# A change to a kernel

A Trainium2 kernel in raw Bass. Each change is traced through the code before it is run; then its result is given, and at the end why.

## The inputs

The reference program's inputs, by name, type and shape:

~~~text
x: float32 [64, 3, 96, 96]
cls_tok: float32 [1, 1, 192]
L0_tok_W: float32 [192, 768]
L0_tok_b: float32 [192]
L0_attn_W_Q: float32 [12, 192, 64]
L0_attn_b_Q: float32 [12, 64]
L0_attn_W_K: float32 [12, 192, 64]
L0_attn_b_K: float32 [12, 64]
L0_attn_W_V: float32 [12, 192, 64]
L0_attn_b_V: float32 [12, 64]
L0_attn_W_O: float32 [12, 64, 192]
L0_attn_b_O: float32 [192]
L0_ffn_gate_w: float32 [192, 8]
L0_ffn_gate_b: float32 [8]
L0_ffn_w1: float32 [8, 192, 768]
L0_ffn_b1: float32 [8, 768]
L0_ffn_w2: float32 [8, 768, 192]
L0_ffn_b2: float32 [8, 192]
~~~

## The kernel

This version passes the check below. Parts that the changes do not touch are left out, as marked.

~~~python
import concourse.bass as bass
from concourse import mybir
from contextlib import ExitStack
def vit_tower_kernel(nc, x, cls_tok, tok_w, tok_b, w_q, b_q, w_k, b_k, w_v, b_v, w_o, b_o,
                     gate_w, gate_b, w1, b1, w2, b2, out):
    fp32, bf16 = mybir.dt.float32, mybir.dt.bfloat16
    fp32r = mybir.dt.float32r
    i32, u32 = mybir.dt.int32, mybir.dt.uint32
    ALU = mybir.AluOpType
    ACT = mybir.ActivationFunctionType
    AX = mybir.AxisListType
    P = 128
    NI, C, IMG, _ = x.shape
    D, F_IN = tok_w.shape
    KER = 16
    STEP = IMG // KER
    T = STEP * STEP + 1
    H, _, DH = w_q.shape
    HD = H * DH
    E, _, F = w1.shape
# ... lines 21 to 26 left out
    TT = G3 * T
    NT = -(-NI // G3)
    NIT = NT // 2
    NTOK = NI * T
    NPAD = NT * TT
    LAST = NTOK - (NT - 1) * TT
    HC = H // 2
    HB = 4
    NG = H // HB
    KH = F // P
    W2T = 2 * TT
    ROW = D + 2
    REGION = NTOK + P
    NTILE = (2 * NTOK - E) // P + E
# ... lines 41 to 44 left out
    assert NTILE % U == 0 and NT % 2 == 0 and ROWS_A * NI == P
# ... lines 46 to 48 left out
    bqkv_split = nc.dram_tensor("bqkv_split", [2, 3 * HD], fp32).ap()
# ... lines 50 to 52 left out
    with ctx:
        def sb(name, shape, dt=fp32):
            return ctx.enter_context(nc.sbuf_tensor(name, shape, dt))
        def sem(name):
            return ctx.enter_context(nc.semaphore(name))
        bank = [ctx.enter_context(nc.psum_tensor(f"bank{i}", [P, 512], fp32)) for i in range(8)]
        ident = sb("ident", [P, P])
        identb = sb("identb", [TT, TT], bf16)
        mask = sb("mask", [TT, HB * TT], bf16)
        tri = sb("tri", [TT, TT], bf16)
        onesb = sb("onesb", [TT, P], bf16)
        mhalf = sb("mhalf", [P, 1])
        iota8 = sb("iota8", [P, E])
        idtab = sb("idtab", [P, NT])
        tokens = sb("tokens", [P, 2 * E * F])
# ... lines 68 to 72 left out
        assert 4 * NPAD <= 2 * E * F
        wo = sb("wo", [P, HC, D])
        gw0, gw1 = sb("gw0", [P, E]), sb("gw1", [D1 + 1, E])
        w1s = sb("w1s", [P, 2 * E * F])
        xin = [w1s[:, g * C * KER * IMG:(g + 1) * C * KER * IMG] for g in range(2)]
        XE = 2 * C * KER * IMG
        wtok = w1s[:, XE:XE + KF * D].rearrange("p (k d) -> p k d", k=KF)
        tokb, bo = (w1s[:, XE + KF * D + n * D:XE + KF * D + (n + 1) * D] for n in range(2))
        w1a = w1s[:, 0:E * F].rearrange("p (e f) -> p e f", e=E)
        w1b = w1s[:, E * F:2 * E * F].rearrange("p (e f) -> p e f", e=E)
# ... lines 83 to 98 stand in the diff
        w_acc0 = sem("w_acc0")
        const_pool, const_dve = sem("const_pool"), sem("const_dve")
        N_W = 10
        xq_in = [sem(f"xq_in{u}") for u in range(U)]
        with ExitStack() as ca:
            def sba(name, shape, dt=fp32):
                return ca.enter_context(nc.sbuf_tensor(name, shape, dt))
            def sema(name):
# ... lines 107 to 110 left out
            wraw = sba("wraw", [P, 2, 3 * HD])
            maskf = sba("maskf", [TT, HB * TT])
            trif = sba("trif", [TT, TT])
            BW = 3 * HD // 96
# ... lines 115 to 148 left out
            def _(sp):
# ... lines 150 to 165 left out
                for n, w in enumerate((w_q, w_k, w_v)):
                    cols = slice(n * HD, (n + 1) * HD)
                    sp.dma_start(wraw[:, 0, cols].rearrange("c (h e) -> c h e", h=H),
                                  w[:, 0:P, :].rearrange("h c e -> c h e")).then_inc(ld_w, 16)
                    for r in range(2):
                        sp.dma_start(wraw[r * D1:(r + 1) * D1, 1, cols].rearrange("c (h e) -> c h e", h=H),
# ... lines 172 to 203 left out
            def _(act):
                for k in range(KF):
                    act.wait_ge(wt_full, k + 1)
                    nc.scalar.copy(wtok[:, k, :], bank[k][:, 0:D]).then_inc(wt_out, 1)
                for s in range(TILES_A + 3):
                    if s < TILES_A:
# ... lines 210 to 212 left out
                        nc.scalar.copy(pxt[s % 2][:, 0:4, :], bank[2 * (s % 2)][:, :]).then_inc(px_act, 1)
                    if s == 2:
                        act.wait_ge(cls_full, 1)
                        act.wait_ge(const_pool, 5)
                        for part, rows, off in ((XHI, P, 0), (XH1, D1, P), (XHL, D1, P)):
                            last = nc.scalar.copy(xp[0:rows, part, 0:NTOK].rearrange("c (b t) -> c b t", t=T)[:, :, 0],
                                                  bank[7][0:rows, off:off + NI])
                        last.then_inc(xt_out, 1)
                    m = s - 8
                    if 0 <= m < 6:
                        act.wait_ge(ld_w, 16 * N_W)
                        cols = slice(m % 3 * HD, (m % 3 + 1) * HD)
                        nc.scalar.copy(wp[:, (WHI, WHH)[m // 3], cols], wraw[:, m // 3, cols]).then_inc(whi_done, 1)
                    n = s - 3
                    if n >= 0:
                        g, pj = divmod(n, STEP)
                        act.wait_ge(lt_done, n + 1)
                        for part, rows, off in ((XHI, P, 0), (XH1, D1, P), (XHL, D1, P)):
                            last = nc.scalar.copy(columns(n, part, 0, rows),
                                                  bank[6 + n % 2][0:rows, off:off + P].rearrange("c (r b) -> c r b", r=ROWS_A))
                        last.then_inc(xt_out, 1)
                act.wait_ge(bhl_in, 16)
                nc.scalar.copy(wp[D1:D1 + 2, WL1, :], wraw[D1:D1 + 2, 1, :])
                act.wait_ge(w_acc0, 16)
            @block.gpsimd
            def _(pool):
# ... lines 239 to 252 left out
                m4 = maskf[:, :].rearrange("q (h k) -> q h k", h=HB)
                m5 = maskf[:, :].rearrange("q (h b k) -> q h b k", h=HB, b=G3)
                pool.affine_select(out=m4, in_=m4, compare_op=ALU.is_ge, fill=CAUSAL, base=0,
                                   pattern=[[0, HB], [-1, TT]], channel_multiplier=1).then_inc(pool_link, 1)
                pool.wait_ge(pool_link, 4)
                pool.affine_select(out=m5, in_=m5, compare_op=ALU.is_ge, fill=FAR, base=T - 1,
                                   pattern=[[0, HB], [T, G3], [0, T]], channel_multiplier=-1).then_inc(pool_link, 1)
                pool.wait_ge(pool_link, 5)
                pool.affine_select(out=m5, in_=m5, compare_op=ALU.is_ge, fill=FAR, base=0,
                                   pattern=[[0, HB], [-T, G3], [0, T]], channel_multiplier=1).then_inc(pool_link, 1)
# ... lines 263 to 269 left out
                pool.tensor_scalar(ve[2][0:NI, :], mv[2][0:NI, 1:2], EPS, None, ALU.add).then_inc(pool_link, 1)
# ... lines 271 to 273 left out
                pool.tensor_tensor(clsbo[:, :], clsr[:, :], bo[0:NI, :], ALU.add).then_inc(cls_bo, 1)
                for n in range(TILES_A):
                    g, pj = divmod(n, STEP)
                    pool.wait_ge(mv_done, n + 1)
                    pool.tensor_scalar(ve[n % 2][:, :], mv[n % 2][:, 1:2], EPS, None, ALU.add).then_inc(pool_link, 1)
# ... lines 279 to 282 left out
                    pool.tensor_tensor(hbo[g % 2][:, pj, :], hraw[n % 2][:, :], bo[:, :], ALU.add).then_inc(hbo_done, 1)
            @block.vector
            def _(dve):
# ... lines 286 to 304 left out
                def low_tokens(n):
                    dve.wait_ge(xt_out, n + 2)
                    src = bank[6 + n % 2]
                    nc.vector.tensor_tensor(columns(n, XLO, 0, P), src[:, 0:P].rearrange("c (r b) -> c r b", r=ROWS_A),
                                            columns(n, XHI, 0, P).bitcast(fp32), ALU.subtract)
                    nc.vector.tensor_tensor(columns(n, XHL, D1, P), src[0:D1, P:2 * P].rearrange("c (r b) -> c r b", r=ROWS_A),
                                            columns(n, XH1, 0, D1).bitcast(fp32), ALU.subtract).then_inc(xt_low, 1)
                for s in range(TILES_A + 4):
                    if s == 3:
                        dve.wait_ge(xt_out, 1)
                        cls = xp[:, :, 0:NTOK].rearrange("c n (b t) -> c n b t", t=T)[:, :, :, 0]
                        nc.vector.tensor_tensor(cls[:, XLO, :], bank[7][:, 0:NI], cls[:, XHI, :].bitcast(fp32), ALU.subtract)
                        nc.vector.tensor_tensor(cls[D1:P, XHL, :], bank[7][0:D1, P:P + NI],
                                                cls[0:D1, XH1, :].bitcast(fp32), ALU.subtract).then_inc(xt_low, 1)
                    if s == 8:
                        dve.wait_ge(ld_bqkv, 48)
                        link(nc.vector.tensor_copy(bhl[:, 0, :].bitcast(fp32r), braw[:, :]))
                        nc.vector.tensor_tensor(bhl[:, 1, :].bitcast(fp32r), braw[:, :], bhl[:, 0, :], ALU.subtract).then_inc(bhl_done, 1)
                    m = s - 9
                    if 0 <= m < 6:
                        dve.wait_ge(whi_done, m + 1)
                        cols = slice(m % 3 * HD, (m % 3 + 1) * HD)
                        rows = (P, D1)[m // 3]
                        nc.vector.tensor_tensor(wp[0:rows, (WLO, WL1)[m // 3], cols], wraw[0:rows, m // 3, cols],
                                                wp[0:rows, (WHI, WHH)[m // 3], cols].bitcast(fp32), ALU.subtract)
                    if s == 1:
                        dve.wait_ge(cls_rs, 1)
                        dve.wait_ge(cls_mv, 1)
                        nc.vector.tensor_scalar(clsn[:, :], clsr[:, :], mv[2][0:NI, 0:1], rs[2][0:NI, 0:1],
                                                ALU.subtract, ALU.mult).then_inc(cls_xn, 1)
# ... lines 335 to 352 left out
                    if 0 <= n < TILES_A:
# ... lines 354 to 356 left out
                        nc.vector.tensor_scalar(xn[n % 2][:, :], hraw[n % 2][:, :], mv[n % 2][:, 0:1], rs[n % 2][:, 0:1],
                                                ALU.subtract, ALU.mult).then_inc(xn_done, 1)
                    n = s - 1
                    if 0 <= n < TILES_A:
# ... lines 361 to 364 left out
                        nc.vector.tensor_tensor(hraw[n % 2][:, :], bank[4 + n % 2][:, 0:D], tokb[:, :], ALU.add).then_inc(h_done, 1)
# ... lines 366 to 369 left out
            def _(pe):
# ... lines 371 to 376 left out
                for s in range(TILES_A + 3):
                    if s < TILES_A:
# ... lines 379 to 382 left out
                        for k in range(KF):
                            last = nc.tensor.transpose(bank[2 * (s % 2) + k // 4][:, (k % 4) * P:(k % 4 + 1) * P],
                                                       xc[s % 2][:, k * P:(k + 1) * P], ident[:, :])
                        last.then_inc(tr_done, 1)
# ... lines 387 to 391 left out
                    if 0 <= n < TILES_A:
# ... lines 393 to 396 left out
                        for k in range(KF):
                            last = nc.tensor.matmul(bank[4 + n % 2][:, 0:D], pxt[n % 2][:, k, :], wtok[:, k, :],
                                                    start=(k == 0), stop=(k == KF - 1))
                        last.then_inc(emb_done, 1)
                    n = s - 3
                    if n >= 0:
                        pe.wait_ge(xn_done, n + 1)
                        if n >= 1:
# ... lines 405 to 410 stand in the diff
                return cb.enter_context(nc.sbuf_tensor(name, shape, dt))
            def semb(name):
                return cb.enter_context(nc.semaphore(name))
            xs = sbb("xs", [P, 4, W2T], fp32r)
            qk = sbb("qk", [P, HC, 2, W2T])
            vs = [sbb(f"vs{j}", [TT, H, DH]) for j in range(2)]
            pr = [sbb(f"pr{j}", [TT, H, TT]) for j in range(2)]
            mx = [sbb(f"mx{j}", [TT, H]) for j in range(2)]
# ... lines 419 to 424 stand in the diff
            mvb = [sbb(f"mvb{j}", [TT, 2]) for j in range(2)]
            veb = [sbb(f"veb{j}", [TT, 1]) for j in range(2)]
            rsb = [sbb(f"rsb{j}", [TT, 1]) for j in range(2)]
            xr = [[sbb(f"xr{j}{k}", [TT, ROW]) for k in range(2)] for j in range(2)]
            x2t0 = [sbb(f"x2t0{j}", [P, TT]) for j in range(2)]
            x2t1 = [sbb(f"x2t1{j}", [D1 + 1, TT]) for j in range(2)]
            lg = [sbb(f"lg{j}", [TT, E]) for j in range(2)]
            mx8 = [sbb(f"mx8{j}", [TT, 8]) for j in range(2)]
# ... lines 433 to 439 left out
            slf = [sbb(f"slf{j}", [TT, 2]) for j in range(2)]
            sli = [sbb(f"sli{j}", [TT, 2], u32) for j in range(2)]
            b1r = sbb("b1r", [P, E * F // P])
            b1hl = sbb("b1hl", [P, 2, E * F // P])
            padrow = sbb("padrow", [P, ROW])
            padid = sbb("padid", [P, 1], i32)
            cntf, cnti = sbb("cntf", [1, E]), sbb("cnti", [1, E], i32)
            tilef = sbb("tilef", [1, E])
# ... lines 448 to 455 stand in the diff
            full = [semb(f"full{b}") for b in range(8)]
            free = [semb(f"free{b}") for b in range(8)]
            xs_ready, row1_done, p_done = semb("xs_ready"), semb("row1_done"), semb("p_done")
            even_done, scored, sub_done, exp_done = semb("even_done"), semb("scored"), semb("sub_done"), semb("exp_done")
            h2_done, mvb_done, rsb_done, xnb_done = semb("h2_done"), semb("mvb_done"), semb("rsb_done"), semb("xnb_done")
            mask_done, dl_done, el_done = semb("mask_done"), semb("dl_done"), semb("el_done")
            slot_done, row_done = semb("slot_done"), semb("row_done")
            scat = [semb(f"scat{j}") for j in range(2)]
            xr_free = [semb(f"xr_free{j}") for j in range(2)]
            settled = {e.engine: semb(f"settled{n}") for n, e in enumerate((nc.vector, nc.gpsimd))}
            hb_in = [semb(f"hb_in{j}") for j in range(2)]
            acc_w = [semb(f"acc_w{j}") for j in range(2)]
            att_link, tail_link, pool_linkb = semb("att_link"), semb("tail_link"), semb("pool_link_b")
# ... lines 469 to 474 stand in the diff
            POOL_LOW = 3
            def head_of(g, n):
                return 2 * n + g if g < 2 else 2 * HB + n
            def turn(i, jobs, k):
                return i * jobs + k
            block = cb.enter_context(nc.Block())
            @block.sync
            def _(sp):
                def load_hb(i, j, rows=TT):
                    sp.wait_ge(h2_done, i * 2 + (j + 1))
                    sp.dma_start(hb[j][0:rows, :], resid_rows[bass.ds(i * W2T + j * TT, rows), :]).then_inc(hb_in[j], 16)
                def store_h2(i, j, rows=TT):
                    sp.wait_ge(h2_done, i * 2 + (j + 3))
                    sp.dma_start(acc[bass.ds(i * W2T + j * TT, rows), :], h2[j][0:rows, :]).then_inc(acc_w[j], 16)
                for j in range(2):
                    sp.sem_inc(acc_w[j], 1)
# ... lines 491 to 515 left out
                for e in range(E // 2):
                    row = sp.value_load(padtab[0:1, e:e + 1], min_val=e * REGION, max_val=e * REGION + NTOK)
                    sp.dma_start(queue[bass.ds(row, P), :], padrow[:, :]).then_inc(pad_w, 16)
# ... lines 519 to 524 left out
                sp.dma_start(xq[0][:, :], queue[bass.ds(row, P), :]).then_inc(xq_in[0], 16)
# ... lines 526 to 529 left out
            def _(pool):
                def copy_tokens(i):
                    nc.gpsimd.tensor_copy(xs[:, :, :], xp[:, :, bass.ds(i * W2T, W2T)]).then_inc(xs_ready, 1)
                def rstd(i, j):
                    pool.wait_ge(mvb_done, i * 2 + (j + 1))
                    settle(pool)
                    nc.gpsimd.tensor_scalar(veb[j][:, :], mvb[j][:, 1:2], EPS, None, ALU.add).then_inc(pool_linkb, 1)
# ... lines 537 to 542 left out
                def row_copies(i, j):
# ... lines 544 to 546 left out
                    for k in range(2):
                        last = nc.gpsimd.tensor_copy(xr[j][k][:, D + 1:D + 2], idtab[0:TT, bass.ds(i * 2 + j, 1)])
                    last.then_inc(row_done, 1)
                def send_rows(i, j, rows=TT):
# ... lines 551 to 553 left out
                    for k in range(2):
                        nc.gpsimd.indirect_dma_start(
                            out=queue[:, :], out_offset=bass.IndirectOffsetOnAxis(sli[j][0:rows, k:k + 1], 0),
                            in_=xr[j][k][0:rows, :], in_offset=None,
                            bounds_check=(E + 1) * REGION - 1, oob_is_err=True).then_inc(scat[j], 16)
                def low_a(e):
                    pool.wait_ge(hia_done, e + 1)
                    w = w1al[:, e * F:(e + 1) * F]
                    nc.gpsimd.tensor_tensor(w, w1a[:, e, :], w1ah[:, e * F:(e + 1) * F].bitcast(fp32), ALU.subtract)
                def rows_left(i, j):
                    pool.wait_ge(scat[j], i * 32 + 32)
                    pool.sem_inc(xr_free[j], 1)
# ... lines 566 to 580 left out
                for j in range(2):
                    pool.sem_inc(xr_free[j], 1)
                pool.iota(tii[:, :], pattern=[[1, NTILE]], base=0, channel_multiplier=0).then_inc(iotas, 1)
# ... lines 584 to 602 left out
            def _(act):
                def drain(i, b, jobs, k, dst, src):
                    act.wait_ge(full[b], turn(i, jobs, k))
                    nc.scalar.copy(dst, src).then_inc(free[b], 1)
                def qk_out(i, n):
                    drain(i, n % 2, PROJ_JOBS, n // 2 + 1, qk[:, n, :, :].rearrange("p a t -> p (a t)"),
                          bank[n % 2][:, 0:2 * W2T])
                def v_out(i, j):
                    for b in range(2):
                        drain(i, b, PROJ_JOBS, 4 + j, vs[j][:, b * H // 2:(b + 1) * H // 2, 0:DH],
                              bank[b][0:TT, 0:HD // 2].rearrange("p (h e) -> p h e", e=DH))
                def probs(i, j):
                    act.wait_ge(sub_done, i * 2 + (j + 2))
                    nc.scalar.activation(pr[j][:, :, :], pr[j][:, :, :], ACT.Exp, scale=DH ** -0.5).then_inc(exp_done, 1)
                def pt_out(i, b, k, g):
                    drain(i, b, ROT_JOBS, k, pt[g][:, :, :].rearrange("p h k -> p (h k)"), bank[b][0:TT, 0:HB * TT])
                def zt_out(i, b, k, j, c0, n):
                    drain(i, b, ROT_JOBS, k, zt[j][:, c0:c0 + n, :].rearrange("p c t -> p (c t)"), bank[b][:, 0:n * TT])
                def x2_out(i, k, j):
                    act.wait_ge(full[7], turn(i, TAIL_JOBS, k))
                    nc.scalar.copy(x2t0[j][:, :], bank[7][:, 0:TT])
                    nc.scalar.copy(x2t1[j][0:D1, :], bank[7][0:D1, TT:2 * TT]).then_inc(free[7], 1)
                def gate_exp(i, j):
                    act.wait_ge(dl_done, i * 2 + (j + 1))
                    nc.scalar.activation(el[j][:, 0:1], dl[j][:, :], ACT.Exp).then_inc(el_done, 1)
                def high_b(e):
# ... lines 629 to 634 stand in the diff
                    probs(i, 0)
                    v_out(i, 0)
                    v_out(i, 1)
                    then(0)
                    pt_out(i, 5, 1, 0)
                    pt_out(i, 6, 1, 1)
                    fill(i + 1, 0)
                    pt_out(i, 5, 2, 2)
# ... lines 643 to 663 left out
                for b in range(2):
                    act.sem_inc(free[b], 1)
                for n in range(HC):
# ... lines 667 to 671 left out
                def then(n):
                    if n == 0:
                        act.dma_start(w2s[:, :, :, :], w2.rearrange("e (k p) d -> p e k d", p=P)).then_inc(ld_w2, 16)
# ... lines 675 to 677 left out
                        high_a(0)
                    else:
                        for e in range(1, 5):
                            high_a(e)
                body(NIT - 1, fill=lambda i, n: high_b(n), then=then)
                x2_out(NIT - 1, 1, 0)
                high_a(5)
                high_a(6)
# ... lines 686 to 697 stand in the diff
                ATT_LINKS, TAIL_LINKS = 6, 16
                count = {"att": 0, "tail": 0}
                def link_att(i, ins):
                    count["att"] += 1
                    ins.then_inc(att_link, 1)
                    dve.wait_ge(att_link, i * ATT_LINKS + count["att"])
                def link_tail(i, ins):
                    count["tail"] += 1
                    ins.then_inc(tail_link, 1)
                    dve.wait_ge(tail_link, i * TAIL_LINKS + count["tail"])
                def sub_max(i, j):
                    dve.wait_ge(scored, i * 2 + (j + 1))
                    for g in range(NG):
                        sv = bank[2 + g][0:TT, 0:HB * TT].rearrange("q (h k) -> q h k", h=HB)
                        last = nc.vector.reduce_max(mx[j][:, g * HB:(g + 1) * HB], sv, AX.X)
                    link_att(i, last)
                    for g in range(NG):
                        sv = bank[2 + g][0:TT, 0:HB * TT].rearrange("q (h k) -> q h k", h=HB)
                        mb = mx[j][:, g * HB:(g + 1) * HB].rearrange("q (h o) -> q h o", o=1).to_broadcast([TT, HB, TT])
                        last = nc.vector.tensor_tensor(pr[j][:, g * HB:(g + 1) * HB, :], sv, mb, ALU.subtract)
                    last.then_inc(sub_done, 1)
                def norm_probs(i, j):
                    dve.wait_ge(exp_done, i * 2 + (j + 1))
                    link_att(i, nc.vector.reduce_sum(rinv[j][:, :], pr[j][:, :, :], AX.X))
                    link_att(i, nc.vector.reciprocal(rinv[j][:, :], rinv[j][:, :]))
                    nc.vector.tensor_tensor(pr[j][:, :, :], pr[j][:, :, :],
                                            rinv[j][:, :].rearrange("q (h o) -> q h o", o=1).to_broadcast([TT, H, TT]),
                                            ALU.mult).then_inc(p_done, 1)
                def o_out(i, b, k, j):
# ... lines 727 to 729 left out
                    nc.vector.tensor_tensor(h2[j][:, :], bank[b][0:TT, 0:D], hb[j][:, :], ALU.add).then_inc(free[b], 1)
# ... lines 731 to 735 left out
                def norm(i, j):
# ... lines 737 to 739 left out
                    nc.vector.tensor_scalar(xr[j][0][:, 0:D], h2[j][:, :], mvb[j][:, 0:1], rsb[j][:, 0:1],
                                            ALU.subtract, ALU.mult).then_inc(xnb_done, 1)
                def route(i, k, j):
# ... lines 743 to 747 left out
                    nc.vector.tensor_tensor(dl[j][:, :], mx8[j][:, 1:2], mx8[j][:, 0:1], ALU.subtract).then_inc(dl_done, 1)
                    link_tail(i, nc.vector.max_index(ix8[j][:, :], mx8[j][:, :], lg[j][:, :]))
                    link_tail(i, nc.vector.tensor_copy(ixf[j][:, :], ix8[j][:, 0:2]))
                    for n in range(2):
                        last = nc.vector.tensor_scalar(msk[j][:, n, :], iota8[0:TT, :], ixf[j][:, n:n + 1], None, ALU.is_equal)
                    link_tail(i, last)
                    nc.vector.tensor_tensor(mskb[j][:, :], msk[j][:, 0, :], msk[j][:, 1, :], ALU.add).then_inc(mask_done, 1)
                def slots(i, k, j):
                    dve.wait_ge(full[7], turn(i, TAIL_JOBS, k))
                    link_tail(i, nc.vector.tensor_tensor(s8[j][:, 0, :], bank[7][0:TT, 0:E], slot0[0:TT, :], ALU.add))
                    nc.vector.tensor_tensor(slot0[:, :], bank[7][:, E:2 * E], slot0[:, :], ALU.add).then_inc(free[7], 1)
                    for n in range(2):
                        last = nc.vector.tensor_tensor_reduce(out=s8[j][:, 1 + n, :], in0=msk[j][:, n, :], in1=s8[j][:, 0, :],
                                                              scale=1.0, scalar=0.0, op0=ALU.mult, op1=ALU.add,
                                                              accum_out=slf[j][:, n:n + 1])
                    link_tail(i, last)
                    dve.wait_ge(free[7], turn(i, TAIL_JOBS, k + 1))
                    nc.vector.tensor_copy(sli[j][:, :], slf[j][:, :])
                def weights(i, j):
                    dve.wait_ge(el_done, i * 2 + (j + 1))
                    link_tail(i, nc.vector.tensor_scalar(el[j][:, 1:2], el[j][:, 0:1], 1.0, None, ALU.add))
# ... lines 769 to 771 left out
                def low_b(e):
                    dve.wait_ge(hib_done, e + 1)
                    w = w1bl[0:D1, e * F:(e + 1) * F]
                    nc.vector.tensor_tensor(w, w1b[0:D1, e, :], w1bh[0:D1, e * F:(e + 1) * F].bitcast(fp32), ALU.subtract)
                def low_a(e):
                    dve.wait_ge(hia_done, e + 1)
                    w = w1al[:, e * F:(e + 1) * F]
                    nc.vector.tensor_tensor(w, w1a[:, e, :], w1ah[:, e * F:(e + 1) * F].bitcast(fp32), ALU.subtract)
# ... lines 780 to 785 left out
                def body(i, tail=True, low=None):
# ... lines 787 to 805 left out
                    if tail:
                        slots(i - 1, 6, 1)
                        weights(i - 1, 1)
                        assert count["tail"] == TAIL_LINKS
                    if low:
                        low(2, 5)
                    assert count["att"] == ATT_LINKS
# ... lines 813 to 816 left out
                def tables_out():
                    link(nc.vector.tensor_tensor(cntf[:, :], first[:, :], slot0[0:1, :], ALU.add))
# ... lines 819 to 821 left out
                    for n in range(3):
                        d = 1 << n
                        nc.vector.tensor_copy(cum[n + 1][:, 0:d], cum[n][:, 0:d])
                        link(nc.vector.tensor_tensor(cum[n + 1][:, d:E], cum[n][:, d:E], cum[n][:, 0:E - d], ALU.add))
                    link(nc.vector.tensor_tensor(cmp[:, :, :], tif[:, :].rearrange("a (t o) -> a t o", o=1).to_broadcast([1, NTILE, E]),
                                                 cum[3][:, :].rearrange("a (o e) -> a o e", o=1).to_broadcast([1, NTILE, E]), ALU.is_ge))
                    link(nc.vector.tensor_tensor(cmpt[:, :, :], cmp[:, :, :],
                                                 tilef[:, :].rearrange("a (o e) -> a o e", o=1).to_broadcast([1, NTILE, E]), ALU.mult))
                    nc.vector.reduce_sum(et[:, :], cmp[:, :, :], AX.X)
                    link(nc.vector.reduce_sum(before[:, :], cmpt[:, :, :], AX.X))
                    nc.vector.tensor_scalar(used[:, :], et[:, :], float(E), float(P), ALU.is_lt, ALU.mult)
                    link(nc.vector.tensor_tensor(rowf[:, :], tif[:, :], before[:, :], ALU.subtract))
                    link(nc.vector.tensor_tensor(rowf[:, :], rowf[:, :], used[:, :], ALU.mult))
                    link(nc.vector.scalar_tensor_tensor(rowf[:, :], et[:, :], float(REGION), rowf[:, :], ALU.mult, ALU.add))
# ... lines 836 to 841 left out
                dve.sem_inc(sub_done, 1)
                dve.sem_inc(h2_done, 2)
                for b in (5, 6, 7):
                    dve.sem_inc(free[b], 1)
                dve.wait_ge(ld_b1, 16)
                link(nc.vector.tensor_copy(b1hl[:, 0, :].bitcast(fp32r), b1r[:, :]))
                nc.vector.tensor_tensor(b1hl[:, 1, :].bitcast(fp32r), b1r[:, :], b1hl[:, 0, :], ALU.subtract).then_inc(b1_ready, 1)
                dve.wait_ge(iotas, 1)
                nc.vector.tensor_copy(tif[:, :], tii[:, :])
                nc.vector.tensor_scalar(first[:, :], iota8[0:1, :], -float(REGION), float(P - 1), ALU.mult, ALU.add)
# ... lines 852 to 861 left out
                low_parts(9, 10)
                norm(last_tail, 1)
                low_parts(10, 11)
                route(last_tail, 4, 1)
                slots(last_tail, 5, 0)
                weights(last_tail, 0)
                slots(last_tail, 6, 1)
                nc.vector.tensor_copy(padtab[:, :], slot0[0:1, :]).then_inc(tables, 1)
# ... lines 870 to 875 stand in the diff
                def start(i, b, jobs, k):
                    pe.wait_ge(free[b], turn(i, jobs, k))
                def mm_parts(o, w, x, x_stationary):
                    steps = ((WHI, XHI, P), (WLO, XHI, P), (WHI, XLO, P), (WHH, XHL, P), (WL1, XH1, D1 + 2))
                    for n, (wn, xn_, rows) in enumerate(steps):
                        pair = (w(wn, rows), x(xn_, rows))
                        last = mm(o, *(pair[::-1] if x_stationary else pair), start=(n == 0), stop=(n == len(steps) - 1))
                    return last
                def qk_proj(i, c):
                    b, k = c % 2, c // 2 + 1
                    start(i, b, PROJ_JOBS, k)
                    for n in range(2):
                        o = bank[b][:, n * W2T:(n + 1) * W2T]
                        cols = slice(n * HD + c * P, n * HD + (c + 1) * P)
                        last = mm_parts(o, lambda part, rows: wp[0:rows, part, cols],
                                        lambda part, rows: xp[0:rows, part, bass.ds(i * W2T, W2T)], False)
                    last.then_inc(full[b], 1)
                def v_proj(i, j):
                    for b in range(2):
                        start(i, b, PROJ_JOBS, 4 + j)
                        o = bank[b][0:TT, 0:HD // 2]
                        cols = slice(2 * HD + b * HD // 2, 2 * HD + (b + 1) * HD // 2)
                        mm_parts(o, lambda part, rows: wp[0:rows, part, cols],
                                 lambda part, rows: xs[0:rows, part, j * TT:(j + 1) * TT], True).then_inc(full[b], 1)
                def scores(i, j):
                    pe.wait_ge(sub_done, i * 2 + (j + 1))
                    for g in range(NG):
                        mm(bank[2 + g][0:TT, 0:HB * TT], identb[:, :], mask[:, :], start=True, stop=True)
                    def head(g, n):
                        h = head_of(g, n)
                        rows = slice(DH * (h % 2), DH * (h % 2 + 1))
                        q = qk[rows, h // 2, 0, j * TT:(j + 1) * TT]
                        k = qk[rows, h // 2, 1, j * TT:(j + 1) * TT]
                        return mm(bank[2 + g][0:TT, n * TT:(n + 1) * TT], q, k, start=False, stop=True,
                                  skip_group_check=True)
                    head(2, 0)
                    head(2, 2).then_inc(even_done, 1)
                    for n in range(HB):
# ... lines 914 to 917 left out
                    for n in range(HB):
                        last = head(1, n)
                    last.then_inc(scored, 1)
                def pt_job(i, b, k, j, g):
                    pe.wait_ge(p_done, i * 2 + (j + 1))
                    start(i, b, ROT_JOBS, k)
                    for n in range(HB):
                        last = nc.tensor.transpose(bank[b][0:TT, n * TT:(n + 1) * TT], pr[j][:, g * HB + n, :], ident[0:TT, 0:TT])
                    last.then_inc(full[b], 1)
                def pv_job(i, b, k, j, chunks, pt_turns):
# ... lines 928 to 930 left out
                    for m, c in enumerate(chunks):
                        for half in range(2):
                            h = 2 * c + half
                            g, n = (half, c) if h < 2 * HB else (2, h - 2 * HB)
                            last = mm(bank[b][DH * half:DH * (half + 1), m * TT:(m + 1) * TT], vs[j][:, h, :], pt[g][:, n, :],
                                      start=True, stop=True)
                    last.then_inc(full[b], 1)
                def o_job(i, b, k, j, zt_turns):
# ... lines 939 to 941 left out
                    for c in range(HC):
                        last = mm(bank[b][0:TT, 0:D], zt[j][:, c, :], wo[:, c, :], start=(c == 0), stop=(c == HC - 1))
                    last.then_inc(full[b], 1)
# ... lines 945 to 949 left out
                def gate_job(i, k, j):
                    start(i, 7, TAIL_JOBS, k)
                    mm(bank[7][0:TT, 0:E], x2t0[j][:, :], gw0[:, :], start=True, stop=False)
                    mm(bank[7][0:TT, 0:E], x2t1[j][:, :], gw1[:, :], start=False, stop=True).then_inc(full[7], 1)
                def rank_job(i, k, j, rows=TT):
                    pe.wait_ge(mask_done, i * 2 + (j + 1))
                    start(i, 7, TAIL_JOBS, k)
                    mm(bank[7][0:TT, 0:E], tri[0:rows, :], mskb[j][0:rows, :], start=True, stop=True)
                    mm(bank[7][:, E:2 * E], onesb[0:rows, :], mskb[j][0:rows, :], start=True, stop=True).then_inc(full[7], 1)
                def body(i, tail=True, more=True):
# ... lines 960 to 979 left out
                    pv_job(i, 5, 3, 0, range(4, HC), [(5, 2)])
# ... lines 981 to 1004 left out
                    pv_job(i, 5, 6, 1, range(4, HC), [(5, 5)])
                pe.wait_ge(ld_small, 16 * 4)
                for c in range(HC):
# ... lines 1008 to 1016 left out
                gate_job(last_tail, 2, 0)
                x2_job(last_tail, 3, 1)
                gate_job(last_tail, 4, 1)
                rank_job(last_tail, 5, 0)
                rank_job(last_tail, 6, 1, LAST)
        with ExitStack() as cc:
            def sbc(name, shape, dt=fp32):
                return cc.enter_context(nc.sbuf_tensor(name, shape, dt))
# ... lines 1025 to 1043 stand in the diff
            NLOOP = NTILE // U
            block = cc.enter_context(nc.Block())
            @block.sync
            def _(sp):
                def load_rows(t, u):
                    row = sp.value_load(rowtab[0:1, bass.ds(t, 1)], min_val=0, max_val=E * REGION)
                    sp.dma_start(xq[u][:, :], queue[bass.ds(row, P), :]).then_inc(xq_in[u], 16)
                for u in range(1, U):
                    load_rows(u, u)
                with sp.Fori(0, NLOOP - 1) as i:
                    for u in range(U):
                        sp.wait_ge(y_scaled, i * U + (u + 3))
                        load_rows((i + 1) * U + u, u)
# ... lines 1057 to 1062 stand in the diff
                        pool.wait_ge(y_scaled, i * U + (u + 3))
                        pool.sem_inc(settled, 1)
                        nc.gpsimd.indirect_dma_start(
                            out=acc[:, :], out_offset=bass.IndirectOffsetOnAxis(idx[u][:, :], 0),
                            in_=yout[u][:, :], in_offset=None, bounds_check=NTOK + P - 1, oob_is_err=True,
                            compute_op=ALU.add).then_inc(sent[u], 16)
                        pool.wait_ge(sent[u], i * 16 + 16)
                        pool.sem_inc(added, 1)
            @block.scalar
            def _(act):
                def step(i, u):
                    t = i * U + u
                    act.wait_ge(h_full, t + 1)
                    for n in range(2):
                        last = nc.scalar.activation(hid[:, n * F // 2:(n + 1) * F // 2],
                                                    bank[1 + 2 * (u % 2) + n][:, 0:F // 2], ACT.Gelu)
# ... lines 1079 to 1086 stand in the diff
                    act.wait_ge(added, t + 1)
                    nc.scalar.activation(yout[u][:, :], ysum[u % 2][:, :], ACT.Copy,
                                         scale=xq[u][:, D:D + 1]).then_inc(y_scaled, 1)
                act.sem_inc(gelu_done, 1)
                act.sem_inc(y_scaled, 2)
                step(0, 0)
                def body(i, more=True):
                    for u in range(U):
# ... lines 1095 to 1104 left out
            def _(dve):
                LINKS = 2
                def rows_in(i, u):
# ... lines 1108 to 1111 left out
                    nc.vector.tensor_copy(xh1[v][0:D1, :], bank[0][0:D1, P:2 * P]).then_inc(link_c, 1)
                    nc.vector.tensor_copy(xhl[v][0:D1, :], bank[0][0:D1, P:2 * P]).then_inc(link_c, 1)
                    dve.wait_ge(link_c, t * LINKS + 2)
                    nc.vector.tensor_tensor(xl0[v][:, :], bank[0][:, 0:P], xh0[v][:, :].bitcast(fp32), ALU.subtract)
                    nc.vector.tensor_tensor(xhl[v][D1:P, :], bank[0][0:D1, P:2 * P], xh1[v][0:D1, :].bitcast(fp32),
                                            ALU.subtract).then_inc(xt_ready, 1)
                    dve.wait_ge(xq_in[u], i * 16 + 16)
                    dve.wait_ge(added, t + 1)
# ... lines 1120 to 1127 stand in the diff
                    dve.wait_ge(y_full, t + 1)
# ... lines 1129 to 1139 stand in the diff
                    for u in range(U):
                        rest(i, u)
                        if u < U - 2:
                            rows_in(i, u + 2)
                        elif more:
                            rows_in(i + 1, u + 2 - U)
                        add_bias(i, u)
                with dve.Fori(0, NLOOP - 1) as i:
                    body(i)
                body(NLOOP - 1, more=False)
# ... lines 1150 to 1156 stand in the diff
                    pe.wait_ge(xt_ready, t + 1)
                    nc.tensor.transpose(bank[0][:, 0:P], xq[u][:, 0:P], ident[:, :])
                    nc.tensor.transpose(bank[0][0:D1, P:2 * P], xq[u][:, P:D], ident[:, :]).then_inc(xt_full, 1)
                def up(i, u, e):
                    t = i * U + u
                    v = u % 2
                    pe.wait_ge(xt_ready, t + 2)
                    for n in range(2):
                        o = bank[1 + 2 * (u % 2) + n][:, 0:F // 2]
                        cols = bass.ds(e * F + n * F // 2, F // 2)
                        mm(o, xh0[v][:, :], w1ah[:, cols], start=True, stop=False)
                        mm(o, xh0[v][:, :], w1al[:, cols], start=False, stop=False)
                        mm(o, xl0[v][:, :], w1ah[:, cols], start=False, stop=False)
                        mm(o, xhl[v][:, :], w1bh[:, cols], start=False, stop=False)
                        last = mm(o, xh1[v][:, :], w1bl[:, cols], start=False, stop=True)
                    last.then_inc(h_full, 1)
                def transpose_hidden(i, u):
                    t = i * U + u
                    pe.wait_ge(gelu_done, t + 2)
                    for k in range(KH):
                        last = nc.tensor.transpose(bank[5 + k // 4][:, (k % 4) * P:(k % 4 + 1) * P],
                                                   hid[:, k * P:(k + 1) * P], ident[:, :])
                        if k in (3, KH - 1):
# ... lines 1180 to 1191 stand in the diff
                def body(i, more=True):
                    for u in range(U):
                        transpose_hidden(i, u)
                        if u < U - 2:
                            transpose_rows(i, u + 2)
                        elif more:
                            transpose_rows(i + 1, u + 2 - U)
                        if u < U - 1:
                            up(i, u + 1, expert(i * U + u + 1))
                        elif more:
                            up(i + 1, 0, expert((i + 1) * U))
                        down(i, u, expert(i * U + u))
# ... lines 1204 to 1210 stand in the diff
_INS = ["x", "cls_tok", "L0_tok_W", "L0_tok_b", "L0_attn_W_Q", "L0_attn_b_Q", "L0_attn_W_K", "L0_attn_b_K",
        "L0_attn_W_V", "L0_attn_b_V", "L0_attn_W_O", "L0_attn_b_O", "L0_ffn_gate_w", "L0_ffn_gate_b",
        "L0_ffn_w1", "L0_ffn_b1", "L0_ffn_w2", "L0_ffn_b2"]
def kernel(**inputs):
    import numpy as np
    import concourse.bacc as bacc
    from concourse.bass_utils import run_bass_kernel_spmd
    nc = bacc.Bacc("TRN2", target_bir_lowering=False, num_devices=1)
# ... lines 1219 to 1229 left out
~~~

## The check

Each version is built for the chip and then run in the instruction-level simulator with its race detector on. The run must end, and the outputs must be finite and agree with the reference within bounds. A version can fail by a data race, a semaphore race, a deadlock, NaN or inf, wrong values, a read of memory that it has not written, or a refusal by the build. The simulator fills memory that was never written with NaN and refuses most reads of bytes that still belong to an earlier tile. The race detector takes semaphore waits and drains, with what follows from them, as order. Queue order serves between TensorE's matmuls and transposes, except in the row-tile case below; on another engine it does not order a compute instruction's write after an earlier compute instruction's read, whatever the distance. It also counts as data races, when nothing orders them, two engines on one PSUM bank and 32-partition quadrant, reads included; two matmuls from different row tiles of one tiling mode into one bank and quadrant; and two Pool instructions in which different Q7 cores both read or both write the same 16 partitions, the cores being counted from each operand's start partition. A wait on an engine's compute instruction covers its earlier compute instructions. Most reads of SBUF or PSUM bytes last written under another tensor's name are refused, padding included.

## Change 1, to the kernel above

~~~diff
--- before.py
+++ after.py
@@ -83,16 +83,19 @@
         w1al = w1s[:, :].bitcast(fp32r)[:, 0:E * F]
         w1bl = w1s[:, :].bitcast(fp32r)[0:D1 + 2, E * F:2 * E * F]
         assert XE + KF * D + 2 * D <= 2 * E * F
-        WHI, WLO, WHH, WL1 = range(4)
-        with nc.sbuf_tensor("wp", [P, 4, 3 * HD], fp32r) as wp:
-            pass
-        w2s = sb("w2s", [P, E, KH, D])
-        assert 4 * 3 * HD <= E * KH * D
         b2s = sb("b2s", [P, E, D])
         slot0 = sb("slot0", [P, E])
         xq = [sb(f"xq{u}", [P, ROW]) for u in range(U)]
         rowtab, exptab = sb("rowtab", [1, NTILE], i32), sb("exptab", [1, NTILE], i32)
         padtab = sb("padtab", [1, E], i32)
+        WHI, WLO, WHH, WL1 = range(4)
+        W2N = E * KH * D
+        with nc.sbuf_tensor("w2lh", [P, 2, W2N], fp32r) as w2lh:
+            pass
+        with nc.sbuf_tensor("wp", [P, 4, 3 * HD], fp32r) as wp:
+            pass
+        w2s = sb("w2s", [P, E, KH, D])
+        assert 4 * 3 * HD <= W2N
         ld_tokw, ld_small, ld_cls = sem("ld_tokw"), sem("ld_small"), sem("ld_cls")
         ld_bias, tables = sem("ld_bias"), sem("tables")
         ld_w, ld_w1, ld_w2 = sem("ld_w"), sem("ld_w1"), sem("ld_w2")
@@ -405,6 +408,11 @@
                             pe.wait_ge(xt_low, n)
                         nc.tensor.transpose(bank[6 + n % 2][:, 0:P], xn[n % 2][:, 0:P], ident[:, :])
                         nc.tensor.transpose(bank[6 + n % 2][0:D1, P:2 * P], xn[n % 2][:, P:D], ident[:, :]).then_inc(lt_done, 1)
+        POOL_W2 = 4
+        def low_w2(engine, e):
+            cols = slice(e * KH * D, (e + 1) * KH * D)
+            return engine.tensor_tensor(w2lh[:, 0, cols], w2s[:, e, :, :].rearrange("p k d -> p (k d)"),
+                                        w2lh[:, 1, cols].bitcast(fp32), ALU.subtract)
         PROJ_JOBS, ROT_JOBS, TAIL_JOBS = 5, 6, 6
         with ExitStack() as cb:
             def sbb(name, shape, dt=fp32):
@@ -419,6 +427,7 @@
             pt = [sbb(f"pt{g}", [TT, HB, TT]) for g in range(NG)]
             rinv = [sbb(f"rinv{j}", [TT, H]) for j in range(2)]
             zt = [sbb(f"zt{j}", [P, HC, TT]) for j in range(2)]
+            assert 4 * W2T + HC * 2 * W2T + 2 * HD + 2 * H * TT + 2 * H + NG * HB * TT + 2 * H + HC * TT >= W2N
             hb = [sbb(f"hb{j}", [TT, D]) for j in range(2)]
             h2 = [sbb(f"h2{j}", [TT, D]) for j in range(2)]
             stb = [sbb(f"stb{j}", [TT, 6]) for j in range(2)]
@@ -448,8 +457,7 @@
             cum = [tilef] + [sbb(f"cum{n}", [1, E]) for n in range(1, 4)]
             first = sbb("first", [1, E])
             tii, tif = sbb("tii", [1, NTILE], i32), sbb("tif", [1, NTILE])
-            cmp, cmpt = (pr[j][0:1, :, :].rearrange("a h k -> a (h k)")[:, 0:NTILE * E].rearrange("a (t e) -> a t e", e=E)
-                         for j in range(2))
+            cmp, cmpt = sbb("cmp", [1, NTILE, E]), sbb("cmpt", [1, NTILE, E])
             et, before = sbb("et", [1, NTILE]), sbb("before", [1, NTILE])
             used = sbb("used", [1, NTILE])
             rowf = sbb("rowf", [1, NTILE])
@@ -469,6 +477,7 @@
             ld_b1, b1_ready, b1_w, b1_in = semb("ld_b1"), semb("b1_ready"), semb("b1_w"), semb("b1_in")
             iotas, pads, pad_w, link_b = semb("iotas"), semb("pads"), semb("pad_w"), semb("link_b")
             pad_w2 = semb("pad_w2")
+            hiw2_done = semb("hiw2_done")
             hia_done, hib_done = semb("hia_done"), semb("hib_done")
             def settle(engine):
                 engine.sem_inc(settled[engine.engine], 1)
@@ -629,6 +638,10 @@
                     nc.scalar.copy(w1bh[:, e * F:(e + 1) * F], w1b[:, e, :]).then_inc(hib_done, 1)
                 def high_a(e):
                     nc.scalar.copy(w1ah[:, e * F:(e + 1) * F], w1a[:, e, :]).then_inc(hia_done, 1)
+                def high_w2(e0, e1):
+                    for e in range(e0, e1):
+                        nc.scalar.copy(w2lh[:, 1, e * KH * D:(e + 1) * KH * D],
+                                       w2s[:, e, :, :].rearrange("p k d -> p (k d)")).then_inc(hiw2_done, 1)
                 def body(i, tail=True, fill=qk_out, then=lambda n: None):
                     if tail:
                         x2_out(i - 1, 1, 0)
@@ -686,12 +699,16 @@
                 x2_out(NIT - 1, 3, 1)
                 gate_exp(NIT - 1, 0)
                 high_a(7)
+                act.wait_ge(ld_w2, 16)
+                high_w2(0, 3)
                 gate_exp(NIT - 1, 1)
+                high_w2(3, 6)
                 act.wait_ge(pads, 1)
                 act.wait_ge(tables, 1)
                 for e in range(E // 2, E):
                     row = act.value_load(padtab[0:1, e:e + 1], min_val=e * REGION, max_val=e * REGION + NTOK)
                     act.dma_start(queue[bass.ds(row, P), :], padrow[:, :]).then_inc(pad_w2, 16)
+                high_w2(6, E)
                 act.wait_ge(pad_w2, 16 * (E // 2))
             @block.vector
             def _(dve):
@@ -870,6 +887,9 @@
                 weights(last_tail, 1)
                 tables_out()
                 low_parts(11, 13)
+                for e in range(E - POOL_W2):
+                    dve.wait_ge(hiw2_done, e + 1)
+                    low_w2(nc.vector, e)
             @block.tensor
             def _(pe):
                 mm = nc.tensor.matmul
@@ -1025,19 +1045,22 @@
             def semc(name):
                 return cc.enter_context(nc.semaphore(name))
             idx = [sbc(f"idx{u}", [P, 1], u32) for u in range(U)]
+            w2_high = sbc("w2_high", [P, W2N], fp32r)
             xh0 = [sbc(f"xh0{u}", [P, P], fp32r) for u in range(2)]
             xl0 = [sbc(f"xl0{u}", [P, P], fp32r) for u in range(2)]
             xhl = [sbc(f"xhl{u}", [P, P], fp32r) for u in range(2)]
             xh1 = [sbc(f"xh1{u}", [D1 + 2, P], fp32r) for u in range(2)]
             hid = sbc("hid", [P, F])
-            hidt = sbc("hidt", [P, KH, P])
+            hidth, hidtl = sbc("hidth", [P, KH, P], fp32r), sbc("hidtl", [P, KH, P], fp32r)
             ysum = [sbc(f"ysum{u}", [P, D]) for u in range(2)]
             yout = [sbc(f"yout{u}", [P, D]) for u in range(U)]
             settled = semc("settled_c")
             link_c = semc("link_c")
+            w2_ready = semc("w2_ready")
             xt_full, xt_ready = semc("xt_full"), semc("xt_ready")
             h_full, gelu_done = semc("h_full"), semc("gelu_done")
-            ht_full, ht_dve, ht_act = semc("ht_full"), semc("ht_dve"), semc("ht_act")
+            ht_full, ht_high, ht_low = semc("ht_full"), semc("ht_high"), semc("ht_low")
+            y_half = semc("y_half")
             y_full, y_added, y_scaled = semc("y_full"), semc("y_added"), semc("y_scaled")
             sent = [semc(f"sent{u}") for u in range(U)]
             added = semc("added")
@@ -1057,6 +1080,9 @@
                 sp.wait_ge(added, NTILE + U)
             @block.gpsimd
             def _(pool):
+                for e in range(E - POOL_W2, E):
+                    last = low_w2(nc.gpsimd, e)
+                last.then_inc(w2_ready, 1)
                 pool.sem_inc(added, U)
                 with pool.Fori(0, NLOOP) as i:
                     for u in range(U):
@@ -1079,8 +1105,11 @@
                     last.then_inc(gelu_done, 1)
                 def rest(i, u):
                     t = i * U + u
-                    act.wait_ge(ht_full, t * 2 + 2)
-                    nc.scalar.copy(hidt[:, 4:KH, :], bank[6][:, 0:(KH - 4) * P]).then_inc(ht_act, 1)
+                    for n in range(2):
+                        act.wait_ge(ht_full, t * 2 + (n + 1))
+                        act.wait_ge(ht_low, t * 2 + (n + 1))
+                        nc.scalar.copy(hidth[:, 4 * n:min(4 * n + 4, KH), :],
+                                       bank[5 + n][:, 0:min(4, KH - 4 * n) * P]).then_inc(ht_high, 1)
                 def scale(i, u):
                     t = i * U + u
                     act.wait_ge(y_added, t + 2)
@@ -1120,8 +1149,11 @@
                     nc.vector.tensor_copy(idx[u][:, :], xq[u][:, D + 1:D + 2])
                 def rest(i, u):
                     t = i * U + u
-                    dve.wait_ge(ht_full, t * 2 + 1)
-                    nc.vector.tensor_copy(hidt[:, 0:4, :], bank[5][:, 0:4 * P]).then_inc(ht_dve, 1)
+                    for n in range(2):
+                        dve.wait_ge(ht_high, t * 2 + (n + 1))
+                        cols = slice(4 * n, min(4 * n + 4, KH))
+                        nc.vector.tensor_tensor(hidtl[:, cols, :], bank[5 + n][:, 0:min(4, KH - 4 * n) * P],
+                                                hidth[:, cols, :].bitcast(fp32), ALU.subtract).then_inc(ht_low, 1)
                 def add_bias(i, u):
                     t = i * U + u
                     e = dve.value_load(exptab[0:1, bass.ds(t, 1)], min_val=0, max_val=E - 1)
@@ -1129,11 +1161,15 @@
                     dve.wait_ge(y_scaled, t + 1)
                     nc.vector.tensor_tensor(ysum[u % 2][:, :], bank[7][:, 0:D],
                                             b2s[:, :, :].rearrange("p e d -> p (e d)")[:, bass.ds(e * D, D)],
+                                            ALU.add).then_inc(y_half, 1)
+                    dve.wait_ge(y_half, t + 1)
+                    nc.vector.tensor_tensor(ysum[u % 2][:, :], bank[7][:, D:2 * D], ysum[u % 2][:, :],
                                             ALU.add).then_inc(y_added, 1)
                 for v in range(2):
                     nc.vector.memset(xh1[v][D1:D1 + 2, :].bitcast(fp32), 1.0)
                 dve.sem_inc(y_added, 1)
                 dve.sem_inc(xt_ready, 1)
+                dve.sem_inc(ht_low, 2)
                 rows_in(0, 0)
                 rows_in(0, 1)
                 def body(i, more=True):
@@ -1150,7 +1186,6 @@
             @block.tensor
             def _(pe):
                 mm = nc.tensor.matmul
-                w2_f = w2s[:, :, :, :].rearrange("p e k d -> p (e k d)")
                 def transpose_rows(i, u):
                     t = i * U + u
                     pe.wait_ge(xq_in[u], i * 16 + 16)
@@ -1180,12 +1215,15 @@
                             last.then_inc(ht_full, 1)
                 def down(i, u, e):
                     t = i * U + u
-                    pe.wait_ge(ht_dve, t + 1)
-                    pe.wait_ge(ht_act, t + 1)
+                    pe.wait_ge(ht_high, t * 2 + 2)
                     pe.wait_ge(y_added, t + 1)
                     for k in range(KH):
-                        last = mm(bank[7][:, 0:D], hidt[:, k, :], w2_f[:, bass.ds(e * (KH * D) + k * D, D)],
-                                  start=(k == 0), stop=(k == KH - 1))
+                        mm(bank[7][:, 0:2 * D], hidth[:, k, :], w2lh[:, :, bass.ds(e * (KH * D) + k * D, D)],
+                           start=(k == 0), stop=(k == KH - 1))
+                    pe.wait_ge(ht_low, t * 2 + 4)
+                    for k in range(KH):
+                        last = mm(bank[7][:, D:2 * D], hidtl[:, k, :], w2lh[:, 1, bass.ds(e * (KH * D) + k * D, D)],
+                                  start=False, stop=True, skip_group_check=True)
                     last.then_inc(y_full, 1)
                 def expert(t):
                     return pe.value_load(exptab[0:1, bass.ds(t, 1)], min_val=0, max_val=E - 1)
@@ -1204,7 +1242,7 @@
                 transpose_rows(0, 0)
                 up(0, 0, expert(0))
                 transpose_rows(0, 1)
-                pe.wait_ge(ld_w2, 16)
+                pe.wait_ge(w2_ready, 1)
                 with pe.Fori(0, NLOOP - 1) as i:
                     body(i)
                 body(NLOOP - 1, more=False)
~~~

### Trace

1. Hunks in order.
- Top: `b2s`, `slot0`, `xq`, `rowtab`, `padtab` move ahead of `wp`. `w2lh` [P, 2, W2N] is opened and closed, then `wp` likewise, then `w2s` is kept.
- 405: `POOL_W2`, `low_w2`.
- 419, 448: an assert on phase-B sizes; `cmp`, `cmpt` get tensors of their own.
- 469, 629, 686: `hiw2_done`; ACT's `high_w2` writes `w2lh[:, 1, ...]`.
- 870: DVE runs `low_w2` for e = 0 to 3.
- 1025: phase C gains `w2_high`, `hidth`, `hidtl` and the semaphores `w2_ready`, `ht_high`, `ht_low`, `y_half`.
- 1057: Pool runs `low_w2` for e = 4 to 7 and raises `w2_ready`.
- 1079, 1120: ACT and DVE split the hidden transpose out of banks 5 and 6.
- 1129, 1180: `down` writes 2D columns of bank 7; DVE adds the two halves.

2. Addresses. `with nc.sbuf_tensor("w2lh", ...) as w2lh: pass` frees its space at once, so `wp` and `w2s` start where it started. `w2s` holds W2N fp32 per partition, so it lies exactly under `w2lh[:, 0]`. `w2lh[:, 1]` begins at the end of `w2s`; call that address B. The printed lines after `w2s` create only semaphores, so B is where each phase's stack begins. The omitted lines of phases A and B are not seen to allocate from `ctx`.

3. Phase B: does `high_w2` overwrite live data? The range [B, B + 4·W2N) covers `xs` through at most `zt`, by the new assert. `high_w2(0, 3)` follows ACT's `x2_out(NIT - 1, 3, 1)`, which waits `full[7]`. That increment comes from the last x2 job on PE, issued after the last attention work. The skill pages say matmuls complete in program order, so PE's reads of `xs`, `qk`, `vs`, `pt` and `zt` are over. DVE's use of `mx`, `rinv` and `pr` comes before its `p_done`, which PE consumed. `cmp` and `cmpt`, formerly in `pr`, have moved away, which closes the use by `tables_out`. Pool's `copy_tokens` writes `xs` before `v_proj` reads it.

4. `w2s` itself: `act.wait_ge(ld_w2, 16)` precedes `high_w2`. DVE waits `hiw2_done >= e + 1`, then subtracts in place: it reads `w2s[:, e]` and writes the same bytes as `w2lh[:, 0, cols]`, same index for same index. These are fp32 operands with two SBUF inputs; the Vector engine's two-port mode, which the skill warns about for overlap, is not available to `tensor_tensor`. ACT finishes e = 4 to 7 before its block ends, so Pool's reads in phase C follow the block boundary.

5. Phase C's layout. The printed order is
`idx = [sbc(f"idx{u}", [P, 1], u32) for u in range(U)]`
`w2_high = sbc("w2_high", [P, W2N], fp32r)`.
`w2_high` is never accessed; its only role is to reserve the space of `w2lh[:, 1]`. Is it at B? Lines 1022 to 1024 are `with`, `def sbc`, `return`, and the hunk begins with `semc`, so `idx0` is the first tensor of the phase. Thus `idx0` sits at B, the other `idx` follow, and `w2_high` starts U slots later. Whatever the padding of a slot, `w2lh[:, 1, 0:1]` is `idx[0]`. The reservation does protect `xh0` onward, since its end is past B + 4·W2N, but not the head.

6. Who touches these bytes? DVE in `rows_in(0, 0)`: `nc.vector.tensor_copy(idx[u][:, :], xq[u][:, D + 1:D + 2])`, with u = 0, writes a token number as u32 over the high part of expert 0's first weight, k = 0, column 0. `rows_in(0, 1)` does so for `idx[1]`. Nothing rewrites `w2lh[:, 1]` for expert 0 in phase C: Pool's loop writes only part 0, for e = 4 to 7.

7. Who reads them? In `down(0, 0, expert(0))`, k = 0: `w2lh[:, :, bass.ds(e * (KH * D) + k * D, D)]`. The tables come from counting tiles per expert, `et` being the number of cumulative counts not above t. Tile 0 is therefore of expert 0 unless that expert received no token; any tile of expert 0 meets the same bytes. The range then starts at `w2lh[:, 1, 0]`, which is `idx[0]`.
Is the write of `idx[0]` before that read? PE runs `up(0, 1)` before `down(0, 0)`, and `up` waits `xt_ready >= 3`: one from `dve.sem_inc`, one each from `rows_in(0, 0)` and `rows_in(0, 1)`. DVE's third increment comes after the `idx[0]` copy on its queue, and a wait covers earlier instructions. So on every schedule the read finds bytes last written under `idx0`, and the check refuses that.

8. Is there also a race? `idx[1]` is written after `rows_in(0, 1)` raised `xt_ready`. `down(0, 0)` waits `ht_high >= 2`, and ACT's two increments need `ht_low >= 1` and `>= 2`, both met by `dve.sem_inc(ht_low, 2)`, issued before any `rows_in`; `y_added >= 1` comes from the initial increment. Nothing orders the `idx[1]` copy before the first matmul, so an unordered pair on those bytes exists as well. It concerns the same matmul. The indirect DMA would also read an untouched `idx`, so its addresses stay good.

9. Remaining places. ACT on bank 5 for tile t waits `ht_low >= 2t + 1`, that is DVE's n = 0 of tile t − 1; at t = 0 the initial 2 serves. DVE on bank 5 waits `ht_high >= 2t + 1`, after ACT's read. PE's next transposes follow `ht_low >= 2t + 4`, both halves of tile t. `hidth` is rewritten only after `ht_full` of the next tile, issued behind the last `down`. No bank conflict there.

10. Bank 7: 2D columns must fit 512, and the printed `[:, D:2 * D]` with D above 128 needs D ≤ 256; `bank[6 + n % 2][0:D1, P:2 * P]` is consistent. The k = 0 `start` clears the bank's bits and sets those of 2D columns; the `hidtl` matmuls with `start=False` add to columns D to 2D. The sum is high·low + high·high + low·high. DVE's `y_half` wait orders its two additions, each with one PSUM input. Legal.

11. Weighing. The certain fault is step 7: the placeholder lies after `idx`, so expert 0's high weights are read where `idx0` was last written. The race of step 8 touches the same matmul and could be what is reported; a small integer read as fp32 is a tiny number in place of a weight. The forecast is a refused read of another tensor's bytes in `down`.

Verdict before the run: it reads memory that it has not written, or goes out of bounds (chance of passing: 6 in 100).

### Result

The version failed with a data race.

~~~text
RaceCondition: Single-core race (core 0)
READ(w2lh) without proper synchronization with prior op WRITE(idx1) which is DVE instruction #904, but this READ is only synchronized with DVE instructions through #903.
Prior Instruction I-3593 : DVE TensorCopy wait:S[added]>=2 out=[dt.uint32@idx1_set:[[1, 128], [1, 1]]] in=[dt.float32@xq1_set+193:[[194, 128], [1, 1]]] 
Current Instruction I-4099 :  PE Matmult out=[dt.float32@bank7_set:[[512, 128], [1, 384]]] in=[dt.float32r@w2lh_set:R[PE_tmp_4097][[18432, 128], [9216, 2], [1, 192]], dt.float32r@hidth_set:[[768, 128], [1, 128]]] start_tensor_calc=True stop_tensor_calc=False tile_size=(128, 128) tile_position=(0, 0) 
~~~

## Trying a fix

Steps 5 and 8 found this: DVE instruction #904 is the `idx1` copy, PE's wait reaches only #903, and the matmul reads 9216-element `w2lh` parts. `w2_high` must reserve their high part from B, so it belongs before `idx`; a further wait would leave the overwrite.

~~~diff
--- before.py
+++ after.py
@@ -1045,6 +1045,6 @@
             def semc(name):
                 return cc.enter_context(nc.semaphore(name))
+            w2_high = sbc("w2_high", [P, W2N], fp32r)
             idx = [sbc(f"idx{u}", [P, 1], u32) for u in range(U)]
-            w2_high = sbc("w2_high", [P, W2N], fp32r)
             xh0 = [sbc(f"xh0{u}", [P, P], fp32r) for u in range(2)]
             xl0 = [sbc(f"xl0{u}", [P, P], fp32r) for u in range(2)]
~~~

With `w2_high` first, its bytes coincide with `w2lh[:, 1]`, and all `idx` tensors lie behind them. This removes both the race and the overwrite by `idx0`. The space total and the addresses from `xh0` onward stay the same. The remaining risk is a later fault in phase C that the early stop hid; the waits on `ht_high`, `ht_low` and `y_half` appear to close, so a pass is likely. Chance of passing: 90 in 100.

The patched version passed the check.

The pass confirms that the order of two lines was the fault, and that the waits on `ht_high`, `ht_low` and `y_half` hold under the check; the patched version was not run on a chip. The patch cures the fault: it adds no wait, gives up no part of the change, and has one hunk. The try's "reads 9216-element `w2lh` parts" needs a limit: 9216 is the length of a part and the step between the two, and the matmul reads only 192 columns of each.

## Why change 1 failed

The rule is the checker's, shown in the message: a read of bytes that another engine wrote must be ordered after that write, by a semaphore wait, a drain or what follows from them, under whatever tensor name the write was made. Before the change `down` read `w2s` through `w2_f`. That tensor stays allocated through every phase, so no `idx` shared its bytes and no wait on the `idx` copies was needed.

A chip would be harmed: by the code, token numbers overwrite high parts of expert 0's weights that phase C never rewrites, whatever the order (not run). How far the outputs would move is not shown.

The trace in hindsight. Step 8 found the reported pair exactly. The ranking in step 11 was wrong. It put the ordered `idx[0]` bytes first, as a refused read under another tensor's name, because step 7 is certain on every schedule. It allowed that the race could be what is reported, but gave no ground for the refusal being met first. Both lie in one matmul operand, and the race on `idx[1]` is just as certain, since no wait before the first matmul of `down(0, 0)` covers that copy (the later wait on `ht_low` does, too late for this read); so certainty could not rank them. The check's text gives no order between the two, and the message shows that the race was reported. Step 7's conditions on expert 0 were sound but settled nothing about that order.

Step 2's "only semaphores" and step 5's layout agree with the message, which names `idx1`, and with the pass.

To carry over. When a placeholder tensor reserves space for an alias opened and closed earlier, check that it covers the alias's bytes that are still to be read, so that no other tensor of the phase lies on them; where those bytes begin at the start of the phase's space, as here, it must be allocated first. If one access both reads another tensor's bytes and is not ordered after a write of such bytes, the report may be a race and not a refused read.
